# A change to a kernel

A Trainium2 kernel in raw Bass. Each change is traced through the code before it is run; then its result is given, and at the end why.

## The inputs

From the reference program:

~~~python
kernel_name = 'mk_prb_d1_jaxref_r8_47442a'
_drawn_inputs = setup_inputs
def setup_inputs(seed: int=0):
    np.random.seed(seed)
    _w = jnp.asarray
    def _L0_attn_setup():
        import jax, jax.numpy as jnp
        import numpy as np
        B, N, D_MODEL, H = (4, 256, 128, 16)
        key = jax.random.key(seed)
        k1, k2, k3 = jax.random.split(key, 3)
        x = jax.random.normal(k1, (B, N, D_MODEL), dtype=jnp.float32)
        Wqkv = jax.random.normal(k2, (3 * D_MODEL, D_MODEL), dtype=jnp.float32) * 0.02
        bqkv = jnp.zeros((3 * D_MODEL,), dtype=jnp.float32)
        Wo = jax.random.normal(k3, (D_MODEL, D_MODEL), dtype=jnp.float32) * 0.02
        bo = jnp.zeros((D_MODEL,), dtype=jnp.float32)
        return {'x': x, 'Wqkv': Wqkv, 'bqkv': bqkv, 'Wo': Wo, 'bo': bo}
    _L0_attn_in = _L0_attn_setup()
    def _L0_ffn_setup():
        import jax, jax.numpy as jnp
        import numpy as np
        B, S, E, H, NE, TOP_K = (4, 256, 128, 256, 8, 2)
        key = jax.random.key(seed)
        ks = jax.random.split(key, 5)
        s = 0.02
        return {'x': jax.random.normal(ks[0], (B, S, E), jnp.float32), 'w1': jax.random.normal(ks[1], (NE, E, H), jnp.float32) * s, 'b1': jnp.zeros((NE, H), jnp.float32), 'w2': jax.random.normal(ks[2], (NE, H, H), jnp.float32) * s, 'b2': jnp.zeros((NE, H), jnp.float32), 'w3': jax.random.normal(ks[3], (NE, H, E), jnp.float32) * s, 'b3': jnp.zeros((NE, E), jnp.float32), 'gate_w': jax.random.normal(ks[4], (E, NE), jnp.float32) * s, 'gate_b': jnp.zeros((NE,), jnp.float32)}
    _L0_ffn_in = _L0_ffn_setup()
    _d = {'L0_attn_x': _L0_attn_in['x'], 'L0_attn_Wqkv': _L0_attn_in['Wqkv'], 'L0_attn_bqkv': _L0_attn_in['bqkv'], 'L0_attn_Wo': _L0_attn_in['Wo'], 'L0_attn_bo': _L0_attn_in['bo'], 'L0_ffn_w1': _L0_ffn_in['w1'], 'L0_ffn_b1': _L0_ffn_in['b1'], 'L0_ffn_w2': _L0_ffn_in['w2'], 'L0_ffn_b2': _L0_ffn_in['b2'], 'L0_ffn_w3': _L0_ffn_in['w3'], 'L0_ffn_b3': _L0_ffn_in['b3'], 'L0_ffn_gate_w': _L0_ffn_in['gate_w'], 'L0_ffn_gate_b': _L0_ffn_in['gate_b']}
    _x0 = _d['L0_attn_x']
    _d['L0_attn_x'] = jax.random.normal(jax.random.fold_in(jax.random.key(seed), 1), (16, 512, 128), dtype=_x0.dtype)
    del _x0
    return _d
def setup_inputs(seed=0):
    import zlib
    import numpy as np
    out = dict(_drawn_inputs(seed))
    spreads = {'L0_attn_bqkv': (0.0, 0.357),
     'L0_attn_bo': (0.0, 0.1),
     'L0_ffn_b1': (0.0, 0.8),
     'L0_ffn_b2': (0.0, 0.8),
     'L0_ffn_b3': (0.0, 0.334),
     'L0_ffn_gate_b': (0.0, 0.474)}
    factors = {'L0_attn_Wqkv': 8.0,
     'L0_ffn_w1': 8.0,
     'L0_ffn_w2': 8.0,
     'L0_ffn_w3': 8.0,
     'L0_ffn_gate_w': 2.89}
    for name, (base, spread) in spreads.items():
        noise = np.random.default_rng([zlib.crc32(name.encode()), seed]).standard_normal(out[name].shape)
        drawn = base * np.exp(spread * noise) if base else spread * noise
        out[name] = jnp.asarray(drawn.astype(out[name].dtype))
    for name, factor in factors.items():
        out[name] = (out[name] * factor).astype(out[name].dtype)
    return out
~~~

## The kernel

This version passes the check below. Parts that the changes do not touch are left out, as marked.

~~~python
import concourse.bass as bass
from concourse import mybir
from contextlib import ExitStack
F32, BF16, I32, U32 = mybir.dt.float32, mybir.dt.bfloat16, mybir.dt.int32, mybir.dt.uint32
ALU, ACT, AX = mybir.AluOpType, mybir.ActivationFunctionType, mybir.AxisListType
P = 128
HEADS, HD = 16, 8
NB, SEQ, D = 16, 512, 128
CH = SEQ // P
TILES = NB * CH
NE, HID = 8, 256
SPLITS = 3
STACK = SPLITS * SPLITS * HD
SROWS = STACK + SPLITS
QUAD = 4
UNITS = HEADS // QUAD * CH
VW = 9 * HEADS + 24
SLOT = 256
ETILES = 72
WCOLS = HID + 2 * HID + 2 * D + D + 4
W2AT, W3AT, B3AT, BIAT = HID, 3 * HID, 3 * HID + 2 * D, 3 * HID + 3 * D
MOE0, MOE1, PER = 4, 12, 9
assert (MOE1 - MOE0) * PER == ETILES and ETILES * SLOT >= 2 * NB * SEQ + NE * (SLOT - 1)
EPS = 1e-5
SCALE = 1.0 / float(HD) ** 0.5
def build_block_kernel(nc, x, wq, wk, wv, wo, bq, bk, bv, bo, gate_w, gate_b, wall, ident, tri, iota, prio, out):
    with ExitStack() as ctx:
        def sb(name, shape, dt=F32):
            return ctx.enter_context(nc.sbuf_tensor(name, shape, dt))
        def sem(name):
            return ctx.enter_context(nc.semaphore(name))
        xn = sb("xn", [P, TILES, D])
        wq_s, wk_s, wv_s, wo_s = (sb(n, [P, P]) for n in ("wq_s", "wk_s", "wv_s", "wo_s"))
        bq_s, bk_s = sb("bq_s", [P, 1]), sb("bk_s", [P, 1])
# ... lines 35 to 48 left out
        v_s = [sb(f"v_s{i}", [P, CH, VW]) for i in range(2)]
        probs = sb("probs", [P, CH, QUAD, SEQ])
        mx, mr = sb("mx", [P, CH, HEADS]), sb("mr", [P, CH, HEADS])
        mparts = sb("mparts", [P, CH, SPLITS * HEADS], BF16)
        mT = sb("mT", [SPLITS * HEADS, SEQ], BF16)
        ot = sb("ot", [P, HEADS // QUAD, SEQ])
        rden, att = sb("rden", [P, CH, HEADS]), sb("att", [P, CH, D])
        attT, xres = sb("attT", [P, SEQ]), sb("xres", [P, CH, D])
# ... lines 57 to 62 left out
        def blocks(n, count):
            return ring[:, n * SEQ:(n + count) * SEQ]
# ... lines 65 to 69 left out
        wide = [w_e[i][:, k * SEQ:(k + 1) * SEQ] for i in range(3) for k in range(2)] + [flat(h2)]
        zeros = flat(h1)
        pair_b = flat(xs[0]).bitcast(BF16)
        tri_b, ones_b = flat(xs[1])[:, 0:64].bitcast(BF16), flat(xs[1])[:, 64:128].bitcast(BF16)
        tri_f = flat(xs[2])[:, 0:P]
        gathered = [w_e[i][:, 0:2 * CH * D].rearrange("p (k d) -> p k d", d=D) for i in range(2)]
        outbuf = [w_e[2][:, i * CH * D:(i + 1) * CH * D].rearrange("p (c d) -> p c d", d=D) for i in range(2)]
        psS = ctx.enter_context(nc.psum_tensor("psS", [P, 4, 512], F32))
        psM = ctx.enter_context(nc.psum_tensor("psM", [P, 2, 512], F32))
        psV = ctx.enter_context(nc.psum_tensor("psV", [P, 512], F32))
        psX = ctx.enter_context(nc.psum_tensor("psX", [P, 512], F32))
        first_banks = [psM[:, 0, :], psM[:, 1, :], psX[:, :], psS[:, 3, :]]
        psMT = psV[:, 0:256].bitcast(BF16)
        stack_d = nc.dram_tensor("stack_rows", [2, 2, HEADS, STACK, SEQ], BF16, kind="Internal").ap()
        max_d = nc.dram_tensor("max_rows", [2, SPLITS * HEADS, SEQ], BF16, kind="Internal").ap()
        xs_d = nc.dram_tensor("slot_rows", [ETILES * SLOT, D], F32, kind="Internal").ap()
        ys_d = nc.dram_tensor("slot_outs", [ETILES * SLOT, D], F32, kind="Internal").ap()
        xs_v = xs_d.rearrange("(n p c) d -> n p (c d)", p=P, c=2)
        ys_v = ys_d.rearrange("(n p c) d -> n p (c d)", p=P, c=2)
        x_v = x.rearrange("b (p c) d -> b p (c d)", c=CH)
        out_v = out.rearrange("b (p c) d -> b p (c d)", c=CH)
        LN_GROUPS = 4
        s_const, s_zero, s_cst, s_zset = sem("s_const"), sem("s_zero"), sem("s_cst"), sem("s_zset")
        s_ones = sem("s_ones")
        ROWS = 16 * 2 * SPLITS
        CLEAR = 8 * P
        CONSTANTS = 16 * 14
# ... lines 97 to 107 left out
        s_part, s_rows = sem("s_part"), sem("s_rows")
        s_stack = [[sem(f"s_stack{i}{q}") for q in range(HEADS // QUAD)] for i in range(2)]
        s_vp, s_v = sem("s_vp"), sem("s_v")
        s_mxmm, s_mx, s_mp = sem("s_mxmm"), sem("s_mx"), sem("s_mp")
        s_mt, s_mT, s_mw, s_mrow = sem("s_mt"), sem("s_mT"), sem("s_mw"), sem("s_mrow")
        s_st, s_exp, s_pvu, s_ot = sem("s_st"), sem("s_exp"), sem("s_pvu"), sem("s_ot")
        s_outt, s_rd, s_norm = sem("s_outt"), sem("s_rd"), sem("s_norm")
        s_att, s_attT, s_wo = sem("s_att"), sem("s_attT"), sem("s_wo")
        s_xres, s_xb, s_res = sem("s_xres"), sem("s_xb"), sem("s_res")
        s_scat = sem("s_scat")
        s_w = [sem(f"s_w{i}") for i in range(3)]
        s_xs = [sem(f"s_xs{i}") for i in range(3)]
        s_yst = [sem(f"s_yst{i}") for i in range(3)]
        s_xt, s_xT, s_h1m, s_h1 = sem("s_xt"), sem("s_xT"), sem("s_h1m"), sem("s_h1")
        s_h2m, s_h2, s_ym, s_y = sem("s_h2m"), sem("s_h2"), sem("s_ym"), sem("s_y")
        s_gath = [sem(f"s_gath{i}") for i in range(2)]
        s_out = [sem(f"s_out{i}") for i in range(2)]
        AHEAD = 1
        s_half, s_comb = sem("s_half"), sem("s_comb")
        s_settled = sem("s_settled")
        AUX = ["pv_last", "xq_turn", "xv_turn", "max_turn", "q_proj", "v_proj", "k_proj",
               "out0", "out1", "out2", "out3", "att_turn", "wo"]
        def between(b, moe):
            aux = [(a, None) for a in AUX]
            if isinstance(b, int) and b + 3 >= NB:
                aux = [a for a in aux if a[0] not in ("xq_turn", "q_proj", "k_proj")]
            if isinstance(b, int) and b + 1 >= NB:
                aux = [a for a in aux if a[0] not in ("xv_turn", "max_turn", "v_proj")]
            if not moe:
                return aux
            steps = [aux.pop(0), ("slot_turn", 0), aux.pop(0), ("slot_turn", 1), ("up", 0), aux.pop(0), aux.pop(0)]
            for t in range(PER):
                steps.append(("mid", t))
                if t + 1 < PER:
                    steps.append(("up", t + 1))
                if t + 2 < PER:
                    steps.append(("slot_turn", t + 2))
                steps += [aux.pop(0)] if aux else []
                steps.append(("down", t))
            return steps + aux
        def settle(eng):
            eng.sem_inc(s_settled, 1)
        def has_qk(b):
            return not isinstance(b, int) or b + 3 < NB
        def has_next(b):
            return not isinstance(b, int) or b + 1 < NB
        COMBINED = {12: range(0, 5), 13: range(5, 10), 14: range(10, 14), 15: range(14, 15)}
        def combined(b):
            return COMBINED.get(b, range(0)) if isinstance(b, int) else range(0)
        def batches(eng, body, loop_first=True):
            if loop_first:
                with eng.Fori(0, MOE0 // 2) as i:
                    for par in range(2):
                        body(2 * i + par, i, par, False)
            else:
                for b in range(MOE0):
                    body(b, b // 2, b % 2, False)
            with eng.Fori(MOE0 // 2, MOE1 // 2) as i:
                for par in range(2):
                    body(2 * i + par, i, par, True)
            for b in range(MOE1, NB):
                body(b, b // 2, b % 2, False)
        block = ctx.enter_context(nc.Block())
        @block.sync
        def _(sp):
# ... lines 173 to 182 left out
            for b in range(4, NB, 2):
                sp.dma_start(xn[:, CH * b:CH * (b + 2), :].rearrange("p (b c) d -> p b (c d)", c=CH),
                             x_v[b:b + 2].rearrange("b p k -> p b k")).then_inc(s_x[b // 4], 16)
            def clear(first, last):
                for r in range(first * CLEAR, last * CLEAR, CLEAR):
                    sp.dma_start(xs_d[r:r + CLEAR, :].rearrange("(p r) d -> p (r d)", p=P)
                                 .rearrange("p (i k) -> p i k", i=2),
                                 zeros[:, None, :].to_broadcast([P, 2, SEQ])).then_inc(s_zero, 16)
            def write_rows(g, pair, par, parts=parts):
                sp.wait_ge(s_part, 8 * (g + 1))
                settle(sp)
                if not isinstance(g, int) or g >= 2:
                    for q in range(HEADS // QUAD):
                        sp.wait_ge(s_stack[par][q], 32 * pair)
                for i in range(SPLITS):
                    for side in range(2):
                        rows = stack_d[side, par].rearrange("h (d i j) t -> i j (h d) t", i=SPLITS, j=SPLITS)
                        for_part = rows[i] if side == 0 else rows[:, i]
                        sp.dma_start(for_part.rearrange("n p t -> p n t"),
                                     parts[:, side, i, None, :].to_broadcast([P, SPLITS, SEQ])) \
                            .then_inc(s_rows, 16)
            def read_rows(par, q):
                for side, stack in ((0, qstack), (1, kstack)):
                    sp.dma_start(stack[par][0:STACK, QUAD * q:QUAD * (q + 1), :],
                                 stack_d[side, par, QUAD * q:QUAD * (q + 1)].rearrange("h r t -> r h t")).then_inc(s_stack[par][q], 16)
            def write_max(g, par):
                sp.wait_ge(s_mT, g + 1)
                sp.dma_start(max_d[par], mT[:, :]).then_inc(s_mw, 16)
            def read_max(g, par):
                sp.wait_ge(s_mw, 16 * (g + 1))
                sp.dma_start(qstack[par][STACK:SROWS, :, :],
                             max_d[par].rearrange("(s h) t -> s h t", s=SPLITS)).then_inc(s_mrow, 16)
            def expert_of(n):
                return sp.value_load(etile[0:1, bass.ds(n, 1)], min_val=0, max_val=NE - 1)
            def load_weights(e, t):
                sp.dma_start(w_e[t % 3][:, :], wall[bass.ds(e, 1)].rearrange("e p n -> (e p) n")) \
                    .then_inc(s_w[t % 3], 16)
            def load_rows(n, t):
                sp.dma_start(xs[t % 3][:, :, :].rearrange("p c d -> p (c d)"),
                             xs_v[bass.ds(n, 1)].rearrange("n p k -> (n p) k")).then_inc(s_xs[t % 3], 16)
            sp.wait_ge(s_zset, 1)
            clear(0, 6)
            for g in range(3):
                write_rows(g, g // 2, g % 2, first_parts[g])
                if g < 2:
                    sp.wait_ge(s_rows, ROWS * (g + 1))
                    sp.wait_ge(s_ones, 2 * (g + 1))
                    for q in range(HEADS // QUAD):
                        read_rows(g, q)
                clear((6, 8, 10)[g], (8, 10, 18)[g])
            write_max(0, 0)
            read_max(0, 0)
            def body(b, i, par, moe):
                late = list(combined(b))
                if has_qk(b):
                    if not moe:
                        sp.wait_ge(s_xn, LN_GROUPS)
                    sp.wait_ge(s_xqt, b + 3)
                    sp.dma_start(xq_rows[:, :, :], xn[:, bass.ds(CH * (b + 3), CH), :]).then_inc(s_xqrow, 16)
                if has_next(b):
                    sp.wait_ge(s_xvt, b + 1)
                    sp.dma_start(xv_rows[:, :, :], xn[:, bass.ds(CH * (b + 1), CH), :]).then_inc(s_xvrow, 16)
                sp.wait_ge(s_res, AHEAD + b)
                sp.dma_start(xres[:, :, :].rearrange("p c d -> p (c d)"),
                             x_v[bass.ds(b, 1)].rearrange("b p k -> (b p) k")).then_inc(s_xres, 16)
                if moe:
                    sp.wait_ge(s_scat, 2 * 16 * TILES)
                    sp.wait_ge(s_y, AHEAD + PER * (b - MOE0))
                    settle(sp)
                    for t in range(3):
                        n = PER * (b - MOE0) + t
                        load_rows(n, t)
                        load_weights(expert_of(n), t)
                if not isinstance(b, int) or b + 2 < NB:
                    sp.wait_ge(s_rows, ROWS * (b + 3))
                    for q in range(HEADS // QUAD):
                        sp.wait_ge(s_st, 2 * UNITS * b + 2 * CH * (q + 1))
                        read_rows(par, q)
                        if late:
                            store_out(late.pop(0))
                for g in late:
                    store_out(g)
                if has_next(b):
                    write_max(b + 1, 1 - par)
                    if not moe:
                        read_max(b + 1, 1 - par)
                for t in range(PER if moe else 0):
                    n = PER * (b - MOE0) + t
                    if t + 3 < PER:
                        sp.wait_ge(s_xt, n + 1)
                        load_rows(n + 3, t)
                        settle(sp)
                        e = expert_of(n + 3)
                    sp.wait_ge(s_y, AHEAD + n + 1)
                    if t + 3 < PER:
                        load_weights(e, t)
                    sp.dma_start(ys_v[bass.ds(n, 1)].rearrange("n p k -> (n p) k"),
                                 ys[t % 3][:, :, :].rearrange("p c d -> p (c d)")).then_inc(s_yst[t % 3], 16)
                    if t == 0:
                        read_max(b + 1, 1 - par)
                if has_qk(b):
                    write_rows(b + 3, i + (par + 3) // 2, 1 - par)
            def store_out(g):
                sp.wait_ge(s_comb, g + 1)
                sp.dma_start(out_v[g], outbuf[g % 2].rearrange("p c d -> p (c d)")).then_inc(s_out[g % 2], 16)
            batches(sp, body)
            store_out(NB - 1)
            for i in range(2):
                sp.wait_ge(s_out[i], 16 * NB // 2)
        @block.gpsimd
        def _(pool):
            def split(g, qk_f=qk_f, parts=parts, first=False):
                if not first:
                    pool.wait_ge(s_rows, ROWS * g)
                for side, s_f in ((0, s_qf), (1, s_kf)):
# ... lines 298 to 310 left out
            def scatter(g):
                for t in range(CH * g, CH * (g + 1)):
                    for k in range(2):
                        pool.indirect_dma_start(
                            out=xs_d, out_offset=bass.IndirectOffsetOnAxis(ap=slots[:, k, t:t + 1], axis=0),
                            in_=xn[:, t, :], in_offset=None).then_inc(s_scat, 16)
            def gather(g):
                if g >= 2:
                    pool.wait_ge(s_comb, g - 1)
                for k in range(2):
                    for c in range(CH):
                        t = CH * g + c
                        pool.indirect_dma_start(
                            out=gathered[g % 2][:, CH * k + c, :], out_offset=None, in_=ys_d,
                            in_offset=bass.IndirectOffsetOnAxis(ap=slots[:, k, t:t + 1], axis=0)) \
                            .then_inc(s_gath[g % 2], 16)
# ... lines 327 to 332 left out
            for g in range(3):
                split(g, first_f[g], first_parts[g], True)
                if g == 0:
# ... lines 336 to 338 left out
                    pool.wait_ge(s_ones, 4)
            def body(b, i, par, moe):
                if isinstance(b, int) and b < MOE0:
                    if b == 0:
# ... lines 343 to 345 left out
                    else:
                        pool.wait_ge(s_res, AHEAD + b)
                    for g in range(4 * b, 4 * b + 4):
                        scatter(g)
                for g in combined(b):
                    if g == 0:
                        for i in range(3):
                            pool.wait_ge(s_yst[i], 16 * AHEAD + 16 * ETILES // 3)
                    gather(g)
                pool.wait_ge(s_xres, 16 * (b + 1))
# ... lines 356 to 363 left out
        def _(act):
            def deviation(i):
                act.wait_ge(s_var, i + 1)
                t0, t1 = TILES // LN_GROUPS * i, TILES // LN_GROUPS * (i + 1)
                act.activation(small[:, 3, t0:t1], small[:, 2, t0:t1], ACT.Sqrt).then_inc(s_sd, 1)
            def step(kind, t, b):
                if kind == "pv_last":
                    act.wait_ge(s_pvu, UNITS * (b + 1))
                    act.activation(ot[:, 3, :], psV[:, :], ACT.Copy).then_inc(s_ot, 1)
                elif kind == "xq_turn":
                    act.wait_ge(s_xqt, b + 4)
                    act.activation(xqT[:, :], psX[:, :], ACT.Copy).then_inc(s_xq, 1)
                elif kind == "q_proj":
                    act.wait_ge(s_qp, b + 4)
                    act.wait_ge(s_part, 8 * (b + 3))
                    act.activation(qk_f[:, 0, :], psM[:, 1, :], ACT.Identity, bias=bq_s[:, 0:1]).then_inc(s_qf, 1)
                elif kind == "k_proj":
                    act.wait_ge(s_kp, b + 4)
                    act.activation(qk_f[:, 1, :], psX[:, :], ACT.Identity, bias=bk_s[:, 0:1]).then_inc(s_kf, 1)
                elif kind == "att_turn":
                    act.wait_ge(s_att, b + 1)
                    act.activation(attT[:, :], psM[:, 1, :], ACT.Copy).then_inc(s_attT, 1)
                elif kind in ("up", "mid"):
                    n = PER * (b - MOE0) + t
                    mm, done, bank, dst, at = (s_h1m, s_h1, 0, h1, BIAT) if kind == "up" else \
                        (s_h2m, s_h2, 1, h2, BIAT + 2)
                    act.wait_ge(mm, n + 1)
                    for c in range(2):
                        act.activation(dst[:, c, :], psS[:, bank, c * SLOT:(c + 1) * SLOT], ACT.Gelu,
                                       bias=w_e[t % 3][:, at + c:at + c + 1]).then_inc(done, 1)
            act.wait_ge(s_const, CONSTANTS)
            deviation(0)
            for g in range(3):
# ... lines 397 to 402 left out
                act.wait_ge(s_kp, g + 1)
                act.activation(first_f[g][:, 1, :], psX[:, :], ACT.Identity, bias=bk_s[:, 0:1]).then_inc(s_kf, 1)
            for g in range(NB):
                if g % 4 == 0 and g // 4 + 1 < LN_GROUPS:
                    deviation(g // 4 + 1)
                act.wait_ge(s_gxt, g + 1)
# ... lines 409 to 414 left out
            act.wait_ge(s_rows, 3 * ROWS)
            def body(b, i, par, moe):
                for u in range(UNITS):
                    for half in range(2):
                        act.wait_ge(s_st, 2 * UNITS * b + 2 * u + half + 1)
                        if u >= CH and half == 0:
                            act.wait_ge(s_pvu, UNITS * b + u - CH + 1)
                        act.activation(probs[:, u % CH, 2 * half:2 * half + 2, :],
                                       psS[:, 2 * half:2 * half + 2, :], ACT.Exp, scale=SCALE).then_inc(s_exp, 1)
                    if u % CH == 0 and u:
                        q = u // CH - 1
                        act.wait_ge(s_pvu, UNITS * b + CH * (q + 1))
                        act.activation(ot[:, q, :], psV[:, :], ACT.Copy).then_inc(s_ot, 1)
                for kind, t in between(b, moe):
                    step(kind, t, b)
            batches(act, body)
        @block.tensor
        def _(pe):
            def turn_rows(dst, rows, done):
                for c in range(CH):
                    mm = pe.transpose(dst[:, c * P:(c + 1) * P], rows[:, c, :], ident_s[:, :])
                mm.then_inc(done, 1)
            def max_unit(g, pair, par, h, chunks):
                if h % QUAD == 0 and chunks[0] == 0:
                    pe.wait_ge(s_stack[par][h // QUAD], 32 * (pair + 1))
                for c in chunks:
                    i = CH * h + c
                    if i >= 2:
                        pe.wait_ge(s_mx, 4 * HEADS * g + i - 1)
                    pe.matmul(psM[:, i % 2, :], qstack[par][0:STACK, h, c * P:(c + 1) * P],
                              kstack[par][0:STACK, h, :], start=True, stop=True).then_inc(s_mxmm, 1)
            def pv_unit(b, par, u):
                q, kc = u // CH, u % CH
                pe.wait_ge(s_exp, 2 * UNITS * b + 2 * u + 2)
                if kc == 0 and q:
                    pe.wait_ge(s_ot, 4 * b + q)
                if u == 0:
                    pe.wait_ge(s_v, b + 1)
                for j in range(QUAD):
                    h = QUAD * q + j
                    mm = pe.matmul(psV[32 * j:32 * (j + 1), :], v_s[par][:, kc, 9 * h:9 * h + 32],
                                   probs[:, u % CH, j, :], start=(kc == 0), stop=(kc == CH - 1),
                                   tile_position=(0, 32 * j))
                mm.then_inc(s_pvu, 1)
                return mm
            def step(kind, t, b, par):
                if kind == "pv_last":
                    pv_unit(b, par, UNITS - 1)
                elif kind == "xq_turn":
                    pe.wait_ge(s_xqrow, 16 * (b + 1))
                    turn_rows(psX, xq_rows, s_xqt)
                elif kind == "xv_turn":
                    pe.wait_ge(s_xvrow, 16 * (b + 1))
                    pe.wait_ge(s_mx, 4 * HEADS * (b + 2))
                    turn_rows(psM[:, 0, :], xv_rows, s_xvt)
                elif kind == "max_turn":
                    pe.wait_ge(s_mp, 4 * (b + 2))
                    if not (isinstance(b, int) and b < 0):
                        pe.wait_ge(s_ot, 4 * b + 4)
                    settle(pe)
                    for c in range(CH):
                        mm = pe.transpose(psMT[0:SPLITS * HEADS, c * P:(c + 1) * P], mparts[:, c, :], ident_b[:, :])
                    mm.then_inc(s_mt, 1)
                elif kind == "q_proj":
                    pe.wait_ge(s_xq, b + 4)
                    pe.matmul(psM[:, 1, :], wq_s[:, :], xqT[:, :], start=True, stop=True).then_inc(s_qp, 1)
                elif kind == "k_proj":
                    pe.matmul(psX[:, :], wk_s[:, :], xqT[:, :], start=True, stop=True).then_inc(s_kp, 1)
                elif kind == "v_proj":
                    pe.wait_ge(s_xv, b + 2)
                    for c in range(CH):
                        mm = pe.matmul(psM[:, 0, c * P:(c + 1) * P], xvT[:, c * P:(c + 1) * P], wv_s[:, :],
                                       start=True, stop=True)
                    mm.then_inc(s_vp, 1)
                elif kind in ("out0", "out1", "out2", "out3"):
                    c = int(kind[3])
                    if c == 0:
                        pe.wait_ge(s_ot, 4 * b + 4)
                        if has_next(b):
                            pe.wait_ge(s_mT, b + 2)
                    elif c == 1 and has_qk(b):
                        pe.wait_ge(s_qf, b + 4)
                    elif c == 1 and has_next(b):
                        pe.wait_ge(s_mx, 4 * HEADS * (b + 2))
                    elif c == 2 and has_next(b):
                        pe.wait_ge(s_v, b + 2)
                    elif c == 2:
                        pe.wait_ge(s_res, AHEAD + b)
                    elif c == 3 and has_qk(b):
                        pe.wait_ge(s_kf, b + 4)
                    dst = (psV[:, :], psM[:, 1, :], psM[:, 0, :], psX[:, :])[c]
                    for q in range(HEADS // QUAD):
                        mm = pe.transpose(dst[:, q * P:(q + 1) * P], ot[:, q, c * P:(c + 1) * P], ident_s[:, :])
                    mm.then_inc(s_outt, 1)
                elif kind == "att_turn":
                    pe.wait_ge(s_norm, CH * (b + 1))
                    turn_rows(psM[:, 1, :], att, s_att)
                elif kind == "wo":
                    pe.wait_ge(s_attT, b + 1)
                    for c in range(CH):
                        mm = pe.matmul(psM[:, 0, c * P:(c + 1) * P], attT[:, c * P:(c + 1) * P], wo_s[:, :],
                                       start=True, stop=True)
                    mm.then_inc(s_wo, 1)
                else:
                    n, w = PER * (b - MOE0) + t, w_e[t % 3]
                    third = 16 * (PER // 3 * (b - MOE0) + t // 3 + 1)
                    if kind == "slot_turn":
                        pe.wait_ge(s_xs[t % 3], third)
                        if t:
# ... lines 524 to 526 left out
                        mm.then_inc(s_xt, 1)
                    elif kind == "up":
                        pe.wait_ge(s_w[t % 3], third)
                        pe.wait_ge(s_xT, n + 1)
# ... lines 531 to 535 left out
                        mm.then_inc(s_h1m, 1)
                    elif kind == "mid":
                        pe.wait_ge(s_h1, 2 * n + 2)
                        if t:
# ... lines 540 to 546 left out
                    elif kind == "down":
                        pe.wait_ge(s_h2, 2 * n + 2)
                        if t:
                            pe.wait_ge(s_y, AHEAD + n)
                        for c in range(2):
                            for k in range(2):
# ... lines 553 to 562 left out
            for g in range(3):
# ... lines 564 to 567 left out
                if g:
                    pe.wait_ge(s_kf, g)
                pe.matmul(psX[:, :], wk_s[:, :], xqT[:, :], start=True, stop=True).then_inc(s_kp, 1)
                if g == 0:
                    for c in range(CH):
# ... lines 573 to 595 left out
            for h in range(HEADS):
                if h % 2 and before + h // 2 <= NB:
                    gate(before + h // 2)
                if h % QUAD == 0:
                    pe.wait_ge(s_stack[0][h // QUAD], 32)
                for c in range(CH):
                    if h:
# ... lines 603 to 605 left out
            pe.wait_ge(s_lread, 1)
            step("max_turn", None, -1, 1)
            pe.wait_ge(s_pick, 1)
            pe.wait_ge(s_mx, 4 * HEADS)
            for i, m in enumerate((tri_b, ones_b)):
                mm = pe.matmul(psM[:, i, :], m, pair_b, start=True, stop=True)
            mm.then_inc(s_rank, 1)
            pe.wait_ge(s_ranked, 1)
            pe.wait_ge(s_mT, 1)
            def body(b, i, par, moe):
                if moe:
                    pe.wait_ge(s_y, AHEAD + PER * (b - MOE0))
                elif isinstance(b, int):
                    pe.wait_ge(s_y, AHEAD + ETILES)
                pe.wait_ge(s_res, AHEAD + b)
                pe.wait_ge(s_mrow, 16 * (b + 1))
                for u in range(UNITS):
                    q, kc = u // CH, u % CH
                    for half in range(2):
                        if u:
                            pe.wait_ge(s_exp, 2 * UNITS * b + 2 * u + half - 1)
                        for j in range(2 * half, 2 * half + 2):
                            h = QUAD * q + j
                            mm = pe.matmul(psS[:, j, :], kstack[par][0:SROWS, h, kc * P:(kc + 1) * P],
                                           qstack[par][0:SROWS, h, :], start=True, stop=True)
                        mm.then_inc(s_st, 1)
                    if has_next(b):
                        max_unit(b + 1, i + (par + 1) // 2, 1 - par, u, range(0, 2))
                    if u:
                        mm = pv_unit(b, par, u - 1)
                    if has_next(b):
                        max_unit(b + 1, i + (par + 1) // 2, 1 - par, u, range(2, CH))
                for kind, t in between(b, moe):
                    step(kind, t, b, par)
            batches(pe, body)
        @block.vector
        def _(dve):
            done = [0]
            def link(ins):
                done[0] += 1
                ins.then_inc(s_dve, 1)
                dve.wait_ge(s_dve, done[0])
            dve.sem_inc(s_res, AHEAD)
            dve.sem_inc(s_y, AHEAD)
            for place in s_yst:
                dve.sem_inc(place, 16 * AHEAD)
            dve.sem_inc(s_xv, AHEAD)
            dve.wait_ge(s_const, CONSTANTS)
            dve.tensor_copy(ident_b[:, :], ident_s[:, :])
            dve.tensor_copy(tri_b, tri_f)
            dve.memset(ones_b, 1.0).then_inc(s_cst, 1)
            def layer_norm(i):
# ... lines 658 to 666 left out
                link(dve.tensor_tensor(mean, st[:, :, 1], st[:, :, 4], ALU.add))
                dve.tensor_scalar(mean, mean, 0.5, None, ALU.mult)
                link(dve.tensor_tensor(sq, sq, sq, ALU.mult))
                link(dve.tensor_scalar(sq, sq, 0.25, EPS, ALU.mult, ALU.add))
# ... lines 671 to 677 left out
                ins.then_inc(s_xn, 1)
            def max_unit(g, h, banks=(psM[:, 0, :], psM[:, 1, :]) * 2):
                for c in range(CH):
                    dve.wait_ge(s_mxmm, 4 * HEADS * g + CH * h + c + 1)
                    dve.reduce_max(mx[:, c, h:h + 1], banks[c], AX.X).then_inc(s_mx, 1)
            def split_max(g):
                part = [mparts[:, :, HEADS * i:HEADS * (i + 1)] for i in range(SPLITS)]
                dve.wait_ge(s_mx, 4 * HEADS * (g + 1))
                dve.tensor_scalar(part[0], mx[:, :, :], -1.0, None, ALU.mult).then_inc(s_mp, 1)
                dve.wait_ge(s_mp, 4 * g + 1)
                dve.scalar_tensor_tensor(out=mr[:, :, :], in0=mx[:, :, :], scalar=-1.0, in1=part[0], op0=ALU.mult,
                                         op1=ALU.subtract).then_inc(s_mp, 1)
                dve.wait_ge(s_mp, 4 * g + 2)
                dve.tensor_copy(part[1], mr[:, :, :]).then_inc(s_mp, 1)
                dve.wait_ge(s_mp, 4 * g + 3)
                dve.tensor_tensor(part[2], mr[:, :, :], part[1], ALU.subtract).then_inc(s_mp, 1)
            def step(kind, t, b, par):
                if kind == "xv_turn":
                    dve.wait_ge(s_xvt, b + 2)
                    dve.tensor_copy(xvT[:, :], psM[:, 0, :]).then_inc(s_xv, 1)
                elif kind == "max_turn":
                    dve.wait_ge(s_mt, b + 2)
                    if not (isinstance(b, int) and b < 0):
                        dve.wait_ge(s_mw, 16 * (b + 1))
                    dve.tensor_copy(mT[:, :], psMT[0:SPLITS * HEADS, :]).then_inc(s_mT, 1)
                elif kind == "v_proj":
                    dve.wait_ge(s_vp, b + 2)
                    v = v_s[1 - par][:, :, 0:9 * HEADS].rearrange("p c (h e) -> p c h e", e=9)[:, :, :, 0:HD]
                    dve.tensor_tensor(v, psM[:, 0, :].rearrange("p (c h e) -> p c h e", c=CH, e=HD),
                                      bv_s[:, None, :].to_broadcast([P, CH, D])
                                      .rearrange("p c (h e) -> p c h e", e=HD), ALU.add).then_inc(s_v, 1)
                elif kind in ("out0", "out1", "out2", "out3"):
                    c = int(kind[3])
                    src = (psV[:, :], psM[:, 1, :], psM[:, 0, :], psX[:, :])[c].rearrange("p (h e) -> p h e", e=32)
                    dve.wait_ge(s_outt, CH * b + c + 1)
                    dve.reciprocal(rden[:, c, :], src[:, :, HD]).then_inc(s_rd, 1)
                    dve.wait_ge(s_rd, CH * b + c + 1)
                    dve.tensor_tensor(att[:, c, :].rearrange("p (h e) -> p h e", e=HD), src[:, :, 0:HD],
                                      rden[:, c, :, None].to_broadcast([P, HEADS, HD]), ALU.mult).then_inc(s_norm, 1)
                elif kind == "wo":
                    dve.wait_ge(s_wo, b + 1)
                    dve.wait_ge(s_xb, b + 1)
                    if not (isinstance(b, int) and b >= MOE0):
                        scattered(b)
                    dve.tensor_tensor(xn[:, bass.ds(CH * b, CH), :], psM[:, 0, :].rearrange("p (c d) -> p c d", d=D),
                                      xres[:, :, :], ALU.add).then_inc(s_res, 1)
                elif kind == "slot_turn":
                    n = PER * (b - MOE0) + t
                    dve.wait_ge(s_xt, n + 1)
                    dve.tensor_copy(xT[t % 2][:, :], psS[:, 2, 0:SLOT]).then_inc(s_xT, 1)
                elif kind == "down":
                    n = PER * (b - MOE0) + t
                    dve.wait_ge(s_ym, n + 1)
                    dve.wait_ge(s_yst[t % 3], 16 * AHEAD + 16 * (PER // 3 * (b - MOE0) + t // 3))
                    w = w_e[t % 3][:, B3AT:B3AT + D]
                    dve.tensor_tensor(ys[t % 3][:, :, :], psS[:, 3, 0:2 * D].rearrange("p (c d) -> p c d", d=D),
                                      w[:, None, :].to_broadcast([P, 2, D]), ALU.add).then_inc(s_y, 1)
            def scattered(b):
                if is_moe[0]:
                    dve.wait_ge(s_scat, 2 * 16 * TILES)
                else:
                    dve.wait_ge(s_scat, 2 * 16 * 4 * CH * (b + 1))
            is_moe = [False]
            def route():
# ... lines 742 to 807 left out
                ins.then_inc(s_slots, 1)
            def combine(g):
                if g >= 2:
                    dve.wait_ge(s_out[g % 2], 16 * (g // 2))
                dve.wait_ge(s_gath[g % 2], 16 * 2 * CH * (g // 2 + 1))
                dve.wait_ge(s_res, AHEAD + g + 1)
                for k, gate in enumerate((gate1, gate2)):
                    for c in range(CH):
                        t = CH * g + c
                        before = xn[:, t, :] if k == 0 else outbuf[g % 2][:, c, :]
                        ins = dve.scalar_tensor_tensor(
                            out=outbuf[g % 2][:, c, :], in0=gathered[g % 2][:, CH * k + c, :],
                            scalar=gate[:, t:t + 1], in1=before, op0=ALU.mult, op1=ALU.add)
                    ins.then_inc((s_half, s_comb)[k], 1)
                    if k == 0:
                        dve.wait_ge(s_half, g + 1)
            layer_norm(0)
            dve.wait_ge(s_ones, 1)
            step("v_proj", None, -1, 1)
            for i in range(1, LN_GROUPS):
                layer_norm(i)
            for h in range(HEADS):
                max_unit(0, h, first_banks)
            dve.wait_ge(s_logit, NB)
            dve.tensor_tensor(wide[0].rearrange("p (t e) -> p t e", e=NE), psV[:, :].rearrange("p (t e) -> p t e", e=NE),
                              gb_s[:, None, :].to_broadcast([P, TILES, NE]), ALU.add).then_inc(s_lread, 1)
            split_max(0)
            step("max_turn", None, -1, 1)
            dve.wait_ge(s_ones, 4)
            route()
            def body(b, i, par, moe):
                is_moe[0] = moe
                late = list(combined(b))
                for u in range(UNITS):
                    if has_next(b):
                        max_unit(b + 1, u)
                    if u % 3 == 0 and u and late:
                        combine(late.pop(0))
                if has_next(b):
                    split_max(b + 1)
                for kind, t in between(b, moe):
                    step(kind, t, b, par)
            batches(dve, body)
            combine(NB - 1)
def kernel(**inputs):
    import numpy as np
    import concourse.bacc as bacc
    from concourse.bass_utils import run_bass_kernel_spmd
    get = lambda n: np.asarray(inputs[n])
    x = np.ascontiguousarray(get("L0_attn_x"))
    rows = get("L0_attn_Wqkv").reshape(HEADS, 3, HD, D)
    bias = get("L0_attn_bqkv").reshape(HEADS, 3, HD)
    w1, w2, w3 = get("L0_ffn_w1"), get("L0_ffn_w2"), get("L0_ffn_w3")
    b1, b2, b3 = get("L0_ffn_b1"), get("L0_ffn_b2"), get("L0_ffn_b3")
    wall = np.concatenate([
        w1,
        w2.reshape(NE, 2, P, HID).transpose(0, 2, 1, 3).reshape(NE, P, 2 * HID),
        w3.reshape(NE, 2, P, D).transpose(0, 2, 1, 3).reshape(NE, P, 2 * D),
        np.broadcast_to(b3[:, None, :], (NE, P, D)),
        b1.reshape(NE, 2, P).transpose(0, 2, 1),
        b2.reshape(NE, 2, P).transpose(0, 2, 1)], axis=2)
# ... lines 869 to 879 left out
    args = [nc.dram_tensor(f"in_{n}", a.shape, F32, kind="ExternalInput").ap() for n, a in arrays.items()]
    out = nc.dram_tensor("out", x.shape, F32, kind="ExternalOutput").ap()
# ... lines 882 to 885 left out
~~~

## The check

Each version is built for the chip and then run in the instruction-level simulator with its race detector on. The run must end, and the outputs must be finite and agree with the reference within bounds. A version can fail by a data race, a semaphore race, a deadlock, NaN or inf, wrong values, a read of memory that it has not written, or a refusal by the build. The simulator fills memory that was never written with NaN and refuses most reads of bytes that still belong to an earlier tile.

## Change 1, to the kernel above

~~~diff
--- before.py
+++ after.py
@@ -79,7 +79,7 @@
         psV = ctx.enter_context(nc.psum_tensor("psV", [P, 512], F32))
         psX = ctx.enter_context(nc.psum_tensor("psX", [P, 512], F32))
         first_banks = [psM[:, 0, :], psM[:, 1, :], psX[:, :], psS[:, 3, :]]
-        psMT = psV[:, 0:256].bitcast(BF16)
+        psMT = psX[:, 0:256].bitcast(BF16)
         stack_d = nc.dram_tensor("stack_rows", [2, 2, HEADS, STACK, SEQ], BF16, kind="Internal").ap()
         max_d = nc.dram_tensor("max_rows", [2, SPLITS * HEADS, SEQ], BF16, kind="Internal").ap()
         xs_d = nc.dram_tensor("slot_rows", [ETILES * SLOT, D], F32, kind="Internal").ap()
@@ -125,17 +125,18 @@
         AHEAD = 1
         s_half, s_comb = sem("s_half"), sem("s_comb")
         s_settled = sem("s_settled")
-        AUX = ["pv_last", "xq_turn", "xv_turn", "max_turn", "q_proj", "v_proj", "k_proj",
+        MAX_UNITS = 12
+        AUX = ["pv_last", "xq_turn", "xv_turn", "q_proj", "v_proj", "k_proj",
                "out0", "out1", "out2", "out3", "att_turn", "wo"]
         def between(b, moe):
             aux = [(a, None) for a in AUX]
             if isinstance(b, int) and b + 3 >= NB:
                 aux = [a for a in aux if a[0] not in ("xq_turn", "q_proj", "k_proj")]
             if isinstance(b, int) and b + 1 >= NB:
-                aux = [a for a in aux if a[0] not in ("xv_turn", "max_turn", "v_proj")]
+                aux = [a for a in aux if a[0] not in ("xv_turn", "v_proj")]
             if not moe:
                 return aux
-            steps = [aux.pop(0), ("slot_turn", 0), aux.pop(0), ("slot_turn", 1), ("up", 0), aux.pop(0), aux.pop(0)]
+            steps = [aux.pop(0), ("slot_turn", 0), aux.pop(0), ("slot_turn", 1), ("up", 0), aux.pop(0)]
             for t in range(PER):
                 steps.append(("mid", t))
                 if t + 1 < PER:
@@ -256,16 +257,18 @@
                 if not isinstance(b, int) or b + 2 < NB:
                     sp.wait_ge(s_rows, ROWS * (b + 3))
                     for q in range(HEADS // QUAD):
+                        if q == HEADS // QUAD - 1 and has_next(b):
+                            write_max(b + 1, 1 - par)
+                            read_max(b + 1, 1 - par)
                         sp.wait_ge(s_st, 2 * UNITS * b + 2 * CH * (q + 1))
                         read_rows(par, q)
                         if late:
                             store_out(late.pop(0))
+                elif has_next(b):
+                    write_max(b + 1, 1 - par)
+                    read_max(b + 1, 1 - par)
                 for g in late:
                     store_out(g)
-                if has_next(b):
-                    write_max(b + 1, 1 - par)
-                    if not moe:
-                        read_max(b + 1, 1 - par)
                 for t in range(PER if moe else 0):
                     n = PER * (b - MOE0) + t
                     if t + 3 < PER:
@@ -278,8 +281,6 @@
                         load_weights(e, t)
                     sp.dma_start(ys_v[bass.ds(n, 1)].rearrange("n p k -> (n p) k"),
                                  ys[t % 3][:, :, :].rearrange("p c d -> p (c d)")).then_inc(s_yst[t % 3], 16)
-                    if t == 0:
-                        read_max(b + 1, 1 - par)
                 if has_qk(b):
                     write_rows(b + 3, i + (par + 3) // 2, 1 - par)
             def store_out(g):
@@ -434,11 +435,11 @@
                 for c in range(CH):
                     mm = pe.transpose(dst[:, c * P:(c + 1) * P], rows[:, c, :], ident_s[:, :])
                 mm.then_inc(done, 1)
-            def max_unit(g, pair, par, h, chunks):
-                if h % QUAD == 0 and chunks[0] == 0:
-                    pe.wait_ge(s_stack[par][h // QUAD], 32 * (pair + 1))
-                for c in chunks:
-                    i = CH * h + c
+            def max_tiles(g, pair, par, first, last):
+                for i in range(first, last):
+                    h, c = i // CH, i % CH
+                    if i % (QUAD * CH) == 0:
+                        pe.wait_ge(s_stack[par][h // QUAD], 32 * (pair + 1))
                     if i >= 2:
                         pe.wait_ge(s_mx, 4 * HEADS * g + i - 1)
                     pe.matmul(psM[:, i % 2, :], qstack[par][0:STACK, h, c * P:(c + 1) * P],
@@ -462,6 +463,7 @@
                     pv_unit(b, par, UNITS - 1)
                 elif kind == "xq_turn":
                     pe.wait_ge(s_xqrow, 16 * (b + 1))
+                    pe.wait_ge(s_mT, b + 2)
                     turn_rows(psX, xq_rows, s_xqt)
                 elif kind == "xv_turn":
                     pe.wait_ge(s_xvrow, 16 * (b + 1))
@@ -469,8 +471,6 @@
                     turn_rows(psM[:, 0, :], xv_rows, s_xvt)
                 elif kind == "max_turn":
                     pe.wait_ge(s_mp, 4 * (b + 2))
-                    if not (isinstance(b, int) and b < 0):
-                        pe.wait_ge(s_ot, 4 * b + 4)
                     settle(pe)
                     for c in range(CH):
                         mm = pe.transpose(psMT[0:SPLITS * HEADS, c * P:(c + 1) * P], mparts[:, c, :], ident_b[:, :])
@@ -490,8 +490,6 @@
                     c = int(kind[3])
                     if c == 0:
                         pe.wait_ge(s_ot, 4 * b + 4)
-                        if has_next(b):
-                            pe.wait_ge(s_mT, b + 2)
                     elif c == 1 and has_qk(b):
                         pe.wait_ge(s_qf, b + 4)
                     elif c == 1 and has_next(b):
@@ -502,6 +500,8 @@
                         pe.wait_ge(s_res, AHEAD + b)
                     elif c == 3 and has_qk(b):
                         pe.wait_ge(s_kf, b + 4)
+                    elif c == 3 and has_next(b):
+                        pe.wait_ge(s_mT, b + 2)
                     dst = (psV[:, :], psM[:, 1, :], psM[:, 0, :], psX[:, :])[c]
                     for q in range(HEADS // QUAD):
                         mm = pe.transpose(dst[:, q * P:(q + 1) * P], ot[:, q, c * P:(c + 1) * P], ident_s[:, :])
@@ -617,8 +617,8 @@
                     pe.wait_ge(s_y, AHEAD + PER * (b - MOE0))
                 elif isinstance(b, int):
                     pe.wait_ge(s_y, AHEAD + ETILES)
-                pe.wait_ge(s_res, AHEAD + b)
                 pe.wait_ge(s_mrow, 16 * (b + 1))
+                tiles = [min(4 * HEADS, 4 * HEADS * u // MAX_UNITS) for u in range(UNITS + 1)]
                 for u in range(UNITS):
                     q, kc = u // CH, u % CH
                     for half in range(2):
@@ -629,12 +629,17 @@
                             mm = pe.matmul(psS[:, j, :], kstack[par][0:SROWS, h, kc * P:(kc + 1) * P],
                                            qstack[par][0:SROWS, h, :], start=True, stop=True)
                         mm.then_inc(s_st, 1)
+                    if u == 0:
+                        pe.wait_ge(s_res, AHEAD + b)
+                    middle = (tiles[u] + tiles[u + 1]) // 2
                     if has_next(b):
-                        max_unit(b + 1, i + (par + 1) // 2, 1 - par, u, range(0, 2))
+                        max_tiles(b + 1, i + (par + 1) // 2, 1 - par, tiles[u], middle)
                     if u:
-                        mm = pv_unit(b, par, u - 1)
+                        pv_unit(b, par, u - 1)
                     if has_next(b):
-                        max_unit(b + 1, i + (par + 1) // 2, 1 - par, u, range(2, CH))
+                        max_tiles(b + 1, i + (par + 1) // 2, 1 - par, middle, tiles[u + 1])
+                        if u == UNITS - 2:
+                            step("max_turn", None, b, par)
                 for kind, t in between(b, moe):
                     step(kind, t, b, par)
             batches(pe, body)
@@ -845,6 +850,7 @@
                         combine(late.pop(0))
                 if has_next(b):
                     split_max(b + 1)
+                    step("max_turn", None, b, par)
                 for kind, t in between(b, moe):
                     step(kind, t, b, par)
             batches(dve, body)
~~~

### Trace

1. The diff, hunk by hunk.
 - `psMT` moves from `psV` to `psX`.
 - `MAX_UNITS = 12` is new; "max_turn" leaves `AUX`, and the MoE step list loses one `aux.pop(0)`.
 - SP: `write_max`/`read_max` for b+1 go before q == 3 of the row loop, or into an `elif has_next(b)` before `for g in late`. The later copies go (`max_d`, `qstack[1-par]`, `s_mw`, `s_mrow`).
 - PE: `max_tiles` replaces `max_unit` (`psM`, `s_mx`, `s_mxmm`, `s_stack`).
 - PE steps: xq_turn gains a wait on `s_mT`, max_turn loses `s_ot`, out0 loses `s_mT`, out3 gains it when only `has_next`.
 - PE body: the `s_res` wait moves behind the first scores; max_turn runs at u == 14.
 - DVE: max_turn directly follows `split_max`.

2. `max_tiles` counts. `tiles[u] = min(64, 64*u//12)`: 0, 5, 10, 16, 21, ... 58 at u=11, 64 from u=12 on. Trip u=0 issues tiles 0-1, then 2-4. u=6 covers 32-36. u=11 covers 58-63, and u=12 to 15 cover none. The stack wait fires at i = 0, 16, 32, 48, once per q. Each tile i with i >= 2 waits `s_mx` at 64g+i-1, so the reader of bank i%2 two tiles back has finished. DVE still consumes 64 in order, so the counts agree.

3. Does the psX transpose at u=14 hit a live reader? The earlier psX readers are ACT's k_proj and DVE's out3 of batch b-1. Out3 on PE waited for `s_kf`, and `pe.wait_ge(s_res, AHEAD + b)` at u=0 comes after DVE's out3 reads in DVE's queue. For b=-1, psX held first maxima, and `s_mp` 4 follows `s_mx` 64. No live reader remains.

4. Is psX overwritten before DVE copies mT? For b up to 12, xq_turn waits `s_mT` b+2. For b=13 and 14, out3 takes the new `elif c == 3 and has_next(b)`. At b=15 no max_turn exists. Bank use by `pv_unit` is psV, which is now separate. Ordered.

5. Does the later `s_res` wait expose psS at u=0? The exps of the batch before were waited by pv_last through `s_exp` (2*UNITS*b+32), and the MoE banks' last user, "down", is covered by the `s_y` wait at the body start, with `s_h1`/`s_h2` waited earlier. psM's first tile still follows `s_res`. That move is covered.

6. Do the max rows collide? `read_max` writes partitions 72 to 74 of `qstack[1-par]`, while max_tiles reads 0 to 71. The scores of batch b-1 that read those rows precede this batch's transposes in PE order, and `s_mT` follows them. mT's own overwrite waits `s_mw` 16(b+1). These close.

7. Can SP's new wait on `s_mT` form a cycle? `write_max(b+1)` waits `s_mT` at b+2. That needs DVE past its whole u loop, which contains the combines at u = 3, 6, 9, 12, 15. Each `combine(g)` waits `s_out[g % 2]` at 16*(g//2), met only by SP's own `store_out`. So the late batches need hand tracing.

8. b=12, late 0..4. SP stores 0, 1, 2 at q=0, 1, 2, then blocks in `write_max(13)` before q=3. Combine(2) needs store 0, combine(3) store 1, combine(4) stores 0 and 2. The q=2 store needs scores of u=11, whose predecessors are tiles up to 57, wanting `s_mx` offset 56, so DVE in h=13 is enough. Combine(4) passes, split_max follows, PE at u=14 transposes, and `s_mT` reaches 14. SP then stores 3 and 4.

9. b=13, late 5..9. Since 13+2 = 15 < 16, the row loop runs: stores 5, 6, 7 precede `write_max(14)`. Combine(9) waits `s_out[1]` at 64, met by stores 1, 3, 5, 7. Combine(8) waits `s_out[0]` at 64, met by 0, 2, 4, 6. `s_mT` reaches 15, then stores 8 and 9 go out. Live.

10. b=14, late 10..13. `b + 2 < NB` is 16 < 16, false, so SP takes

 `elif has_next(b): write_max(b + 1, 1 - par)`

 before `for g in late: store_out(g)`. It blocks on `sp.wait_ge(s_mT, g + 1)` with g=15, that is 16. The value is 15: one increment from the prologue and one for each of batches 0 to 13.

11. DVE at b=14: combine(10) after u=3 waits `s_out[0]` at 80, met by stores 0, 2, 4, 6, 8. Combine(11) after u=6 waits `s_out[1]` at 80, met by 1, 3, 5, 7, 9. Combine(12) after u=9 waits `dve.wait_ge(s_out[g % 2], 16 * (g // 2))` = 96 on `s_out[0]`. Only five even stores have been issued, giving 80. The sixth is `store_out(10)`, behind SP's blocked `write_max(15)`.

12. Could anything else raise either semaphore? `s_out` is incremented in `store_out`; the printed DVE pre-increments are `s_res`, `s_y`, `s_yst`, `s_xv`. A hidden extra would also disagree with the closing wait of 128 for eight stores per parity as an exact completion count. `s_mT` 16 needs DVE's step("max_turn") of b=14, after combine(12) in DVE's program order. PE also stalls: tiles beyond DVE's h=9 need later `s_mx` values. The cycle is SP → `s_mT` → DVE → `s_out[0]` → SP, on every schedule. The old order put the late stores before `write_max`.

13. Remaining places. The MoE order still puts xv_turn, with its `s_mx` wait, before q_proj writes psM bank 1. DVE's max_turn precedes slot_turn and its PE partner at u=14 precedes all steps, so both queues agree. In MoE batches SP reads the max rows earlier, after `s_mw`, and no combine is present there. The transpose still writes BF16 into a bitcast of one bank. The left-out parts of `split`, `gate` and `route` do not touch the cycle.

14. Weighing: the psX reuse and the moved `s_res` wait are ordered by printed waits. The certain fault is in batch 14, where SP waits for a max row that DVE can produce only after a store still queued behind that wait. The forecast is a run that completes batches 0 to 13 and then stops with SP, DVE and PE waiting.

Verdict before the run: it deadlocks (chance of passing: 3 in 100).

### Result

The version deadlocked.

~~~text
DeadlockException: Deadlock detected!
simulate(): machine quiescent with 41 timeline(s) still parked — deadlock:
  core 0 I-10553: parked on SemWait { wait: SyncWait { sync_type: semaphore, id: 185, ant_name: Some("s_out0"), wait_mode: sem_ge_imm, wait_value: Some(96), wait_reg: None }, receive_overhead_ns: 11 }
  core 0 I-1095: parked on SemWait { wait: SyncWait { sync_type: semaphore, id: 149, ant_name: Some("s_mT"), wait_mode: sem_ge_imm, wait_value: Some(16), wait_reg: None }, receive_overhead_ns: 0 }
  core 0 I-2178: parked on SemWait { wait: SyncWait { sync_type: semaphore, id: 188, ant_name: Some("s_comb"), wait_mode: sem_ge_imm, wait_value: Some(13), wait_reg: None }, receive_overhead_ns: 8 }
  core 0 I-3473: parked on SemWait { wait: SyncWait { sync_type: semaphore, id: 154, ant_name: Some("s_pvu"), wait_mode: sem_ge_imm, wait_value: Some(232), wait_reg: None }, receive_overhead_ns: 8 }
  core 0 I-7698: parked on SemWait { wait: SyncWait { sync_type: semaphore, id: 146, ant_name: Some("s_mx"), wait_mode: sem_ge_imm, wait_value: Some(1001), wait_reg: None }, receive_overhead_ns: 29 }
[cut]
~~~

## Trying a fix

Steps 10 to 12 found this fault: in batch 14 `write_max(15)` parks on `s_mT` 16, and DVE's `combine(12)` parks on `s_out0` 96, whose sixth increment is the queued `store_out(10)`. The `s_comb`, `s_pvu` and `s_mx` waits follow; the message is cut.

~~~diff
--- before.py
+++ after.py
@@ -265,9 +265,9 @@
                         if late:
                             store_out(late.pop(0))
-                elif has_next(b):
+                for g in late:
+                    store_out(g)
+                if isinstance(b, int) and b + 2 >= NB and has_next(b):
                     write_max(b + 1, 1 - par)
                     read_max(b + 1, 1 - par)
-                for g in late:
-                    store_out(g)
                 for t in range(PER if moe else 0):
                     n = PER * (b - MOE0) + t
~~~

Stores 10 to 13 now wait only for `combine(10)` to `combine(13)`, all before DVE's `split_max(15)`. Store 10 raises `s_out[0]` to 96 and store 11 raises `s_out[1]` to 96, so `s_mT` reaches 16. Batches 12 and 13 already issue the stores their combines need. `s_mrow` still totals 256 for batch 15. The remaining risk is a race in batches 14 and 15 that the deadlock hid; printed waits appear to cover `psX`. Chance of passing: 90 in 100.

The patched version passed the check.

The pass confirms that issuing stores 10 to 13 before `write_max(15)` closes the cycle, and that no race was hidden behind it for the simulator to find; the patched version was not run on a chip. It cures the fault and adds no wait. In batch 14 alone SP returns to the kernel's old order, with the late stores before `write_max`; PE's transpose of the maxima stays at `u == UNITS - 2` there too. Batches 0 to 13 keep the new order, and no other printed place needs mending.

## Why change 1 failed

A wait on an in-order queue must not stand before work that its own signal needs. SP may wait for DVE's "max_turn" only once the stores that the combines before it wait for are issued: `combine(g)` needs `store_out(g - 2)`. In the original kernel the late stores stood before `write_max`.

A chip would hang too; the Trainium skill ("Debugging Trainium Hangs") lists unsatisfiable semaphore waits as a cause.

The trace in hindsight. The trace's forecast was right, and steps 10 and 11 decided it. The value 1001 on `s_mx` confirms the PE stall in step 12.

Step 3 is false in "The earlier psX readers are ACT's k_proj and DVE's out3": ACT's "xq_turn" also reads `psX` into `xqT`. PE's `pe.wait_ge(s_xq, b + 4)` in "q_proj" orders that read, so the step's result stands.

Step 12 inferred from the closing wait of 128 that no left-out line raises `s_out`; the parked wait agrees. Step 13's words on `split`, `gate` and `route` rest on left-out lines. The patched version keeps the `psX` reuse and the moved `s_res` wait, and it passed.

To carry over. When a wait is moved ahead of other work on an in-order queue, trace each branch, the last batches' included: check whether the signal that meets the wait needs, directly or through other engines, any of the work now queued behind it.
